# Reordering the last three groups' MLP layers, with freed look-up PSUM banks and a third queue for the final pair loads

A Trainium2 kernel in raw Bass, reviewed for correctness before it was run.

## The reference

~~~python
import numpy as np
import jax
import jax.numpy as jnp
def _softmax(x, axis=-1):
    return jax.nn.softmax(x, axis=axis)
def _gelu(x):
    return jax.nn.gelu(x, approximate=True)
def _silu(x):
    return jax.nn.silu(x)
def _sigmoid(x):
    return jax.nn.sigmoid(x)
def _layernorm(x, axis=-1, eps=1e-05):
    m = jnp.mean(x, axis=axis, keepdims=True)
    v = jnp.var(x, axis=axis, keepdims=True)
    return (x - m) / jnp.sqrt(v + eps)
def _scatter_add(tgt, idx, src, axis=0):
    return tgt.at[idx].add(src)
def _segment_sum(src, seg, n):
    return jax.ops.segment_sum(src, seg, n)
kernel_name = 'mk_dlrm_tower_d1_rec_r8_e22437'
def setup_inputs(seed: int=0):
    np.random.seed(seed)
    _w = jnp.asarray
    def _rec_inputs():
        import jax
        import jax.numpy as jnp
        _tk = jax.random.key(seed)
        ids = jnp.stack([jax.random.randint(jax.random.fold_in(_tk, 200 + f), (2048,), 0, v, jnp.int32) for f, v in enumerate([12500, 12500, 1250, 125000, 12500, 12500, 1250, 12500, 1000, 1000, 1000, 1000, 12500, 1250, 12500, 1000, 1000, 1000, 1000, 1000, 12500, 12500, 1250, 1000, 1000, 1000])], axis=1)
        tbl_0 = 0.05 * jax.random.normal(jax.random.fold_in(_tk, 500 + 0), (12500, 128), jnp.float32)
        tbl_1 = 0.05 * jax.random.normal(jax.random.fold_in(_tk, 500 + 1), (12500, 128), jnp.float32)
        tbl_2 = 0.05 * jax.random.normal(jax.random.fold_in(_tk, 500 + 2), (1250, 128), jnp.float32)
        tbl_3 = 0.05 * jax.random.normal(jax.random.fold_in(_tk, 500 + 3), (125000, 128), jnp.float32)
        tbl_4 = 0.05 * jax.random.normal(jax.random.fold_in(_tk, 500 + 4), (12500, 128), jnp.float32)
        tbl_5 = 0.05 * jax.random.normal(jax.random.fold_in(_tk, 500 + 5), (12500, 128), jnp.float32)
        tbl_6 = 0.05 * jax.random.normal(jax.random.fold_in(_tk, 500 + 6), (1250, 128), jnp.float32)
        tbl_7 = 0.05 * jax.random.normal(jax.random.fold_in(_tk, 500 + 7), (12500, 128), jnp.float32)
        tbl_8 = 0.05 * jax.random.normal(jax.random.fold_in(_tk, 500 + 8), (1000, 128), jnp.float32)
        tbl_9 = 0.05 * jax.random.normal(jax.random.fold_in(_tk, 500 + 9), (1000, 128), jnp.float32)
        tbl_10 = 0.05 * jax.random.normal(jax.random.fold_in(_tk, 500 + 10), (1000, 128), jnp.float32)
        tbl_11 = 0.05 * jax.random.normal(jax.random.fold_in(_tk, 500 + 11), (1000, 128), jnp.float32)
        tbl_12 = 0.05 * jax.random.normal(jax.random.fold_in(_tk, 500 + 12), (12500, 128), jnp.float32)
        tbl_13 = 0.05 * jax.random.normal(jax.random.fold_in(_tk, 500 + 13), (1250, 128), jnp.float32)
        tbl_14 = 0.05 * jax.random.normal(jax.random.fold_in(_tk, 500 + 14), (12500, 128), jnp.float32)
        tbl_15 = 0.05 * jax.random.normal(jax.random.fold_in(_tk, 500 + 15), (1000, 128), jnp.float32)
        tbl_16 = 0.05 * jax.random.normal(jax.random.fold_in(_tk, 500 + 16), (1000, 128), jnp.float32)
        tbl_17 = 0.05 * jax.random.normal(jax.random.fold_in(_tk, 500 + 17), (1000, 128), jnp.float32)
        tbl_18 = 0.05 * jax.random.normal(jax.random.fold_in(_tk, 500 + 18), (1000, 128), jnp.float32)
        tbl_19 = 0.05 * jax.random.normal(jax.random.fold_in(_tk, 500 + 19), (1000, 128), jnp.float32)
        tbl_20 = 0.05 * jax.random.normal(jax.random.fold_in(_tk, 500 + 20), (12500, 128), jnp.float32)
        tbl_21 = 0.05 * jax.random.normal(jax.random.fold_in(_tk, 500 + 21), (12500, 128), jnp.float32)
        tbl_22 = 0.05 * jax.random.normal(jax.random.fold_in(_tk, 500 + 22), (1250, 128), jnp.float32)
        tbl_23 = 0.05 * jax.random.normal(jax.random.fold_in(_tk, 500 + 23), (1000, 128), jnp.float32)
        tbl_24 = 0.05 * jax.random.normal(jax.random.fold_in(_tk, 500 + 24), (1000, 128), jnp.float32)
        tbl_25 = 0.05 * jax.random.normal(jax.random.fold_in(_tk, 500 + 25), (1000, 128), jnp.float32)
        _rk = jax.random.fold_in(_tk, 7)
        r_dense_features = -0.000520686 + 1.00062 * jax.random.normal(jax.random.fold_in(_rk, 101), (2048, 128), jnp.float32)
        W_top1 = 0.0405887 * jax.random.normal(jax.random.fold_in(_tk, 801), (607, 512), jnp.float32)
        W_top2 = 0.0441942 * jax.random.normal(jax.random.fold_in(_tk, 802), (512, 256), jnp.float32)
        W_top3 = 0.0625 * jax.random.normal(jax.random.fold_in(_tk, 803), (256, 1), jnp.float32)
        b_top1 = jnp.zeros((512,), jnp.float32)
        b_top2 = jnp.zeros((256,), jnp.float32)
        return (r_dense_features, ids, tbl_0, tbl_1, tbl_2, tbl_3, tbl_4, tbl_5, tbl_6, tbl_7, tbl_8, tbl_9, tbl_10, tbl_11, tbl_12, tbl_13, tbl_14, tbl_15, tbl_16, tbl_17, tbl_18, tbl_19, tbl_20, tbl_21, tbl_22, tbl_23, tbl_24, tbl_25, W_top1, b_top1, W_top2, b_top2, W_top3)
    r_dense_features, ids, tbl_0, tbl_1, tbl_2, tbl_3, tbl_4, tbl_5, tbl_6, tbl_7, tbl_8, tbl_9, tbl_10, tbl_11, tbl_12, tbl_13, tbl_14, tbl_15, tbl_16, tbl_17, tbl_18, tbl_19, tbl_20, tbl_21, tbl_22, tbl_23, tbl_24, tbl_25, W_top1, b_top1, W_top2, b_top2, W_top3 = _rec_inputs()
    def _L0_rec_setup():
        import jax, jax.numpy as jnp
        import numpy as np
        F = 26
        N = F + 1
        _TRIU_I, _TRIU_J = np.triu_indices(N, k=1)
        key = jax.random.key(seed)
        k1, k2 = jax.random.split(key)
        B, D = (2048, 128)
        dense_features = jax.random.normal(k1, (B, D), dtype=jnp.float32)
        sparse_features = jax.random.normal(k2, (B, F, D), dtype=jnp.float32)
        return {'dense_features': dense_features, 'sparse_features': sparse_features}
    _L0_rec_all = _L0_rec_setup()
    _L0_rec_in = {k: v for k, v in _L0_rec_all.items() if k in ()}
    del _L0_rec_all
    return {'r_dense_features': r_dense_features, 'ids': ids, 'tbl_0': tbl_0, 'tbl_1': tbl_1, 'tbl_2': tbl_2, 'tbl_3': tbl_3, 'tbl_4': tbl_4, 'tbl_5': tbl_5, 'tbl_6': tbl_6, 'tbl_7': tbl_7, 'tbl_8': tbl_8, 'tbl_9': tbl_9, 'tbl_10': tbl_10, 'tbl_11': tbl_11, 'tbl_12': tbl_12, 'tbl_13': tbl_13, 'tbl_14': tbl_14, 'tbl_15': tbl_15, 'tbl_16': tbl_16, 'tbl_17': tbl_17, 'tbl_18': tbl_18, 'tbl_19': tbl_19, 'tbl_20': tbl_20, 'tbl_21': tbl_21, 'tbl_22': tbl_22, 'tbl_23': tbl_23, 'tbl_24': tbl_24, 'tbl_25': tbl_25, 'W_top1': W_top1, 'b_top1': b_top1, 'W_top2': W_top2, 'b_top2': b_top2, 'W_top3': W_top3}
def reference(r_dense_features, ids, tbl_0, tbl_1, tbl_2, tbl_3, tbl_4, tbl_5, tbl_6, tbl_7, tbl_8, tbl_9, tbl_10, tbl_11, tbl_12, tbl_13, tbl_14, tbl_15, tbl_16, tbl_17, tbl_18, tbl_19, tbl_20, tbl_21, tbl_22, tbl_23, tbl_24, tbl_25, W_top1, b_top1, W_top2, b_top2, W_top3):
    import jax
    import jax.numpy as jnp
    def _L0_rec_ref(dense_features, sparse_features):
        import jax, jax.numpy as jnp
        import numpy as np
        F = 26
        N = F + 1
        _TRIU_I, _TRIU_J = np.triu_indices(N, k=1)
        combined = jnp.concatenate([dense_features[:, None, :], sparse_features], axis=1)
        interactions = jnp.einsum('bnd,bmd->bnm', combined, combined)
        interactions_flat = interactions[:, _TRIU_I, _TRIU_J]
        return jnp.concatenate([dense_features, interactions_flat], axis=1)
    e = jnp.stack([tbl_0[ids[:, 0]], tbl_1[ids[:, 1]], tbl_2[ids[:, 2]], tbl_3[ids[:, 3]], tbl_4[ids[:, 4]], tbl_5[ids[:, 5]], tbl_6[ids[:, 6]], tbl_7[ids[:, 7]], tbl_8[ids[:, 8]], tbl_9[ids[:, 9]], tbl_10[ids[:, 10]], tbl_11[ids[:, 11]], tbl_12[ids[:, 12]], tbl_13[ids[:, 13]], tbl_14[ids[:, 14]], tbl_15[ids[:, 15]], tbl_16[ids[:, 16]], tbl_17[ids[:, 17]], tbl_18[ids[:, 18]], tbl_19[ids[:, 19]], tbl_20[ids[:, 20]], tbl_21[ids[:, 21]], tbl_22[ids[:, 22]], tbl_23[ids[:, 23]], tbl_24[ids[:, 24]], tbl_25[ids[:, 25]]], axis=1)
    z = _L0_rec_ref(r_dense_features, e)
    z = z.reshape(z.shape[0], -1)
    h = jnp.concatenate([z, r_dense_features], axis=1)
    h = jnp.maximum(h @ W_top1 + b_top1, 0.0)
    h = jnp.maximum(h @ W_top2 + b_top2, 0.0)
    y = h @ W_top3
    return y
_drawn_inputs = setup_inputs
def setup_inputs(seed=0):
    import zlib
    import numpy as np
    out = dict(_drawn_inputs(seed))
    spreads = {'b_top1': (0.0, 0.1), 'b_top2': (0.0, 0.1)}
    factors = {}
    for name, (base, spread) in spreads.items():
        noise = np.random.default_rng([zlib.crc32(name.encode()), seed]).standard_normal(out[name].shape)
        drawn = base * np.exp(spread * noise) if base else spread * noise
        out[name] = jnp.asarray(drawn.astype(out[name].dtype))
    for name, factor in factors.items():
        out[name] = (out[name] * factor).astype(out[name].dtype)
    return out
~~~

## The kernel before

This version passed the check below.

~~~python
import numpy as np
import concourse.bass as bass
from concourse import mybir
from contextlib import ExitStack
P = 128
D = 128
TABLES = 26
FEATURES = TABLES + 1
LOOKED = [8, 9, 10, 11, 15, 16, 17, 18, 19, 23]
GATHERED = [k for k in range(TABLES) if k not in LOOKED]
ORDER = [0] + [1 + k for k in LOOKED] + [1 + k for k in GATHERED]
LOOKS = len(LOOKED)
LOOK_PAIRS = LOOKS // 2
ID_SLOTS = 5
AHEAD = 6
FIRST_GATHERED = 1 + LOOKS
PARTS = 8
UNIT_OF = 4
UNITS = len(GATHERED) // UNIT_OF
N = 256
TILES = N // P
TURNS = TILES * UNITS
ROW = 32
QUADS = P // ROW
IN_QUAD = N // QUADS
STEPS = 4
IN_STEP = IN_QUAD // STEPS
BLOCK = P // QUADS
RAWS = 3
SPREAD = 112
SHIFTS = (FEATURES - 1) // 2
CHUNK_I = 9
CHUNKS = FEATURES // CHUNK_I
CHUNK_ROWS = CHUNK_I * SHIFTS
WIDTH = FEATURES + SHIFTS
BANK = 512
H1 = 512
H2 = 256
L1 = H1 // P
L2 = H2 // P
def build(nc, dense_t, index_t, look_rows_t, tables, w1_dense, w1_pairs, b1, w2, b2, w3, y):
    fp32, fp32r, int32, int16 = mybir.dt.float32, mybir.dt.float32r, mybir.dt.int32, mybir.dt.int16
    ALU = mybir.AluOpType
    ACT = mybir.ActivationFunctionType
    batch = dense_t.shape[1]
    groups = batch // N
    table_rows = tables[LOOKED[0]].shape[0] // PARTS
    assert batch % N == 0 and all(tables[k].shape[0] == table_rows * PARTS for k in LOOKED)
    assert SPREAD < table_rows <= P and LOOKS % 2 == 0 and len(GATHERED) % UNIT_OF == 0 and FEATURES <= ROW
    assert TURNS == 8 and STEPS == 4 and LOOKS == 10 and AHEAD == 6 and groups > 3
    ctx = ExitStack()
    with ctx:
        def sbuf(name, shape, dt=fp32):
            return ctx.enter_context(nc.sbuf_tensor(name, shape, dt))
        def psum(name, shape):
            return ctx.enter_context(nc.psum_tensor(name, shape, fp32))
        def sem(name):
            return ctx.enter_context(nc.semaphore(name))
        table_high = sbuf("table_high", [P, LOOKS, PARTS, D], fp32r)
        table_low = sbuf("table_low", [P, LOOKS, PARTS, D], fp32r)
        match = [sbuf(f"match{b}", [P, PARTS, N], fp32r) for b in range(2)]
        look_ids = [sbuf(f"look_ids{b}", [P, 2, N], int16) for b in range(ID_SLOTS)]
        row_number = sbuf("row_number", [P, PARTS], int32)
        turned = [sbuf(f"turned{b}", [D, N * FEATURES + ROW - FEATURES]) for b in range(2)]
        rows = [sbuf(f"rows{b}", [P, len(GATHERED), D]) for b in range(2)]
        index = sbuf("index", [P, groups * TILES, len(GATHERED)], int32)
        grams = sbuf("grams", [P, FEATURES, IN_QUAD])
        pairs = sbuf("pairs", [P, 2, CHUNKS, N])
        hidden1 = sbuf("hidden1", [P, L1, N])
        hidden2 = sbuf("hidden2", [P, L2, N])
        dense = sbuf("dense", [D, batch])
        w1_dense_sum = sbuf("w1_dense_sum", [D, H1])
        w1_pairs_sb = sbuf("w1_pairs_sb", [P, CHUNKS, H1])
        w2_sb = sbuf("w2_sb", [P, L1, H2])
        w3_sb = sbuf("w3_sb", [P, L2])
        b1_sb = sbuf("b1_sb", [P, L1])
        b2_sb = sbuf("b2_sb", [P, L2])
        identity = sbuf("identity", [P, P])
        y_row = sbuf("y_row", [1, 2, N])
        raw = [place.rearrange("p a b -> p (a b)")[0:table_rows, 0:PARTS * D]
               for place in (grams[:], pairs[:].rearrange("p h c n -> p (h c) n"), hidden1[:])]
        w1_dense_second = hidden2[:].rearrange("p a b -> p (a b)")
        by_sample = [turned[b][:, 0:N * FEATURES].rearrange("d (n f) -> d n f", f=FEATURES) for b in range(2)]
        scratch = nc.dram_tensor("scratch", (QUADS, ROW, WIDTH, IN_QUAD), fp32).ap()
        look_ps = [psum(f"look_ps{b}", [P, 2, N]) for b in range(2)]
        mid_ps = [psum(f"mid_ps{b}", [P, BANK]) for b in range(3)]
        layer_banks = psum("layer_banks", [P, 2, 2, N])
        layer_ps = [layer_banks[:, b] for b in range(2)]
        raw_ps = layer_banks[:].rearrange("p b h n -> p (b h n)")[0:table_rows]
        row_number_ps = psum("row_number_ps", [P, PARTS])
        first_index_in = sem("first_index_in")
        index_in = sem("index_in")
        look_ids_in = [sem(f"look_ids_in{b}") for b in range(ID_SLOTS)]
        raw_in = [sem(f"raw_in{b}") for b in range(RAWS)]
        dense_in = [sem(f"dense_in{g}") for g in range(groups)]
        w1_dense_in = sem("w1_dense_in")
        weights_in = sem("weights_in")
        gathered = [[sem(f"gathered{b}_{u}") for u in range(UNITS)] for b in range(2)]
        zeroed = sem("zeroed")
        identity_made = sem("identity_made")
        row_numbers_made = sem("row_numbers_made")
        row_numbers_copied = sem("row_numbers_copied")
        pads_zeroed = sem("pads_zeroed")
        tables_high = sem("tables_high")
        raw_copied = sem("raw_copied")
        tables_split = sem("tables_split")
        weights_summed = sem("weights_summed")
        match_ready = sem("match_ready")
        look_done = sem("look_done")
        looked = sem("looked")
        dense_put = sem("dense_put")
        turn_done = sem("turn_done")
        gram_done = sem("gram_done")
        mid_out = sem("mid_out")
        scratch_in = sem("scratch_in")
        pairs_in = sem("pairs_in")
        last_chunk_in = sem("last_chunk_in")
        layer1_done = sem("layer1_done")
        hidden1_ready = sem("hidden1_ready")
        layer2_done = sem("layer2_done")
        hidden2_ready = sem("hidden2_ready")
        layer3_done = sem("layer3_done")
        y_copied = sem("y_copied")
        y_stored = [sem(f"y_stored{b}") for b in range(2)]
        SCRATCH_DMAS = 2 * 16
        PAIRS_DMAS = CHUNKS * QUADS * 16
        WEIGHT_DMAS = 5 * 16
        def after(eng, sem, count):
            if count > 0:
                eng.wait_ge(sem, count)
        def look_number(g, r):
            if g == 0:
                return 2 * r if r < AHEAD else AHEAD + r
            if g == 1 and r < AHEAD:
                return 2 * r + 1
            return LOOKS * g + r
        def pair_number(g, q):
            if g == 0:
                return 2 * q if q < AHEAD // 2 else AHEAD // 2 + q
            if g == 1 and q < AHEAD // 2:
                return 2 * q + 1
            return LOOK_PAIRS * g + q
        def pair_end(number):
            if number < AHEAD:
                return look_number(number % 2, number // 2 * 2 + 1) + 1
            return 2 * number + 2
        PERIOD = TURNS + STEPS
        def turn_number(g, k):
            if g == 0:
                return k
            first = TURNS + PERIOD * (g - 1)
            if k >= STEPS and g + 1 == groups:
                return first + (10, 11, 12, 13)[k - STEPS]
            return first + (2 * k + 1 if k < STEPS else k + STEPS)
        def gram_number(g, k):
            first = TURNS + PERIOD * g
            if g + 1 == groups:
                return first - PERIOD + (8, 9, 14, 15)[k]
            return first + 2 * k
        block = ctx.enter_context(nc.Block())
        def load_pairs(eng, g, c, signal):
            for s in range(QUADS):
                first = s * ROW * WIDTH + c * CHUNK_I * (WIDTH + 1) + 1
                skewed = bass.AP(scratch.tensor, first * IN_QUAD,
                                 [[(WIDTH + 1) * IN_QUAD, CHUNK_I], [IN_QUAD, SHIFTS], [1, IN_QUAD]])
                eng.dma_start(pairs[0:CHUNK_ROWS, g % 2, c, s * IN_QUAD:(s + 1) * IN_QUAD], skewed).then_inc(signal, 16)
        @block.sync
        def _(sp):
            def load_look_ids(g, q):
                number = pair_number(g, q)
                b = number % ID_SLOTS
                if number >= ID_SLOTS:
                    sp.wait_ge(match_ready, pair_end(number - ID_SLOTS))
                sp.dma_start(look_ids[b][:].rearrange("p r n -> p (r n)"),
                             look_rows_t[number:number + 1, :].broadcast_to([P, 2 * N])).then_inc(look_ids_in[b], 16)
            def load_raw(r):
                b = r % RAWS
                rows_of = tables[LOOKED[r]].rearrange("(p c) d -> p (c d)", c=PARTS)
                after(sp, tables_split, r - RAWS + 1)
                sp.dma_start(raw[b][0:SPREAD], rows_of[0:SPREAD]).then_inc(raw_in[b], 16)
                sp.dma_start(raw[b][SPREAD:table_rows], rows_of[SPREAD:table_rows]).then_inc(raw_in[b], 16)
            def load_dense(g):
                sp.dma_start(dense[:, g * N:(g + 1) * N], dense_t[:, g * N:(g + 1) * N]).then_inc(dense_in[g], 16)
            def repack(g):
                sp.wait_ge(mid_out, gram_number(g, STEPS - 1) + 1)
                after(sp, pairs_in, PAIRS_DMAS * g)
                flat = scratch.rearrange("s i j x -> (s i) j x")
                sp.dma_start(flat[:, 0:FEATURES], grams[:]).then_inc(scratch_in, 16)
                sp.dma_start(flat[:, FEATURES:WIDTH], grams[:, 0:SHIFTS]).then_inc(scratch_in, 16)
                sp.wait_ge(scratch_in, SCRATCH_DMAS * (g + 1))
                after(sp, layer1_done, 2 * (g - 1))
                for c in range(CHUNKS if g + 1 < groups else CHUNKS - 1):
                    load_pairs(sp, g, c, pairs_in)
            def store_y(g):
                sp.wait_ge(y_copied, g + 1)
                sp.dma_start(y[:, g * N:(g + 1) * N], y_row[:, g % 2, :]).then_inc(y_stored[g % 2], 16)
            sp.dma_start(index[:, 0], index_t[:, 0:len(GATHERED)]).then_inc(first_index_in, 16)
            load_raw(0)
            load_look_ids(0, 0)
            load_look_ids(1, 0)
            load_raw(1)
            load_raw(2)
            load_look_ids(0, 1)
            load_look_ids(1, 1)
            load_look_ids(0, 2)
            load_raw(3)
            load_raw(4)
            load_look_ids(1, 2)
            load_look_ids(0, 3)
            load_raw(5)
            load_raw(6)
            load_look_ids(0, 4)
            load_raw(7)
            load_look_ids(1, 3)
            load_raw(8)
            load_look_ids(1, 4)
            load_raw(9)
            load_dense(0)
            sp.wait_ge(gram_done, 1)
            load_dense(1)
            load_look_ids(2, 0)
            sp.wait_ge(look_done, look_number(1, 6) + 1)
            sp.dma_start(w1_dense_sum[:], w1_dense[:, 0, :]).then_inc(w1_dense_in, 16)
            load_look_ids(2, 1)
            sp.wait_ge(look_done, look_number(1, 7) + 1)
            sp.dma_start(w1_dense_second, w1_dense[:, 1, :]).then_inc(w1_dense_in, 16)
            load_look_ids(2, 2)
            sp.wait_ge(look_done, look_number(1, 8) + 1)
            sp.dma_start(w1_pairs_sb[0:CHUNK_ROWS], w1_pairs).then_inc(weights_in, 16)
            sp.dma_start(b1_sb[:], b1).then_inc(weights_in, 16)
            sp.wait_ge(look_done, look_number(1, 9) + 1)
            sp.dma_start(w2_sb[:], w2).then_inc(weights_in, 16)
            sp.dma_start(b2_sb[:], b2).then_inc(weights_in, 16)
            sp.dma_start(w3_sb[:], w3).then_inc(weights_in, 16)
            for g in range(1, groups):
                if g + 1 < groups:
                    load_dense(g + 1)
                    load_look_ids(g + 1, 3)
                repack(g - 1)
                if g + 1 < groups:
                    load_look_ids(g + 1, 4)
                if g >= 2 and g + 1 < groups:
                    store_y(g - 2)
                if g + 2 < groups:
                    for q in range(AHEAD // 2):
                        load_look_ids(g + 2, q)
            repack(groups - 1)
            store_y(groups - 3)
            store_y(groups - 2)
            store_y(groups - 1)
            for b in range(2):
                sp.wait_ge(y_stored[b], 16 * (groups // 2))
        @block.gpsimd
        def _(pool):
            nc.gpsimd.iota(row_number[:], pattern=[[1, PARTS]], base=0,
                           channel_multiplier=PARTS).then_inc(row_numbers_made, 1)
            nc.gpsimd.memset(identity[:], 0.0).then_inc(zeroed, 1)
            pool.wait_ge(zeroed, 1)
            nc.gpsimd.affine_select(out=identity[:], in_=identity[:], compare_op=ALU.not_equal, fill=1.0,
                                    base=0, pattern=[[-1, P]], channel_multiplier=1).then_inc(identity_made, 1)
            pool.wait_ge(first_index_in, 16)
            for j in range(groups * TILES):
                if j == 1:
                    pool.wait_ge(index_in, 16)
                for u in range(UNITS):
                    after(pool, turn_done, UNITS * (j - 2) + u + 1)
                    for n in range(UNIT_OF):
                        at = u * UNIT_OF + n
                        pool.indirect_dma_start(
                            out=rows[j % 2][:, at, :], out_offset=None, in_=tables[GATHERED[at]],
                            in_offset=bass.IndirectOffsetOnAxis(ap=index[:, j, at:at + 1], axis=0),
                        ).then_inc(gathered[j % 2][u], 16)
            pool.wait_ge(scratch_in, SCRATCH_DMAS * groups)
            pool.wait_ge(layer1_done, 2 * (groups - 2))
            load_pairs(pool, groups - 1, CHUNKS - 1, last_chunk_in)
        @block.tensor
        def _(pe):
            def look(g, r):
                number, pair = look_number(g, r), pair_number(g, r // 2)
                if g == 0:
                    pe.wait_ge(tables_split, r + 1)
                after(pe, looked, pair - 1)
                pe.wait_ge(match_ready, number + 1)
                for c in range(PARTS):
                    for part in (table_high, table_low):
                        last = nc.tensor.matmul(look_ps[pair % 2][:, r % 2, :], part[0:table_rows, r, c, :],
                                                match[number % 2][0:table_rows, c, :],
                                                start=(c == 0 and part is table_high),
                                                stop=(c == PARTS - 1 and part is table_low))
                last.then_inc(look_done, 1)
            def turn(g, k):
                j, u = g * TILES + k // UNITS, k % UNITS
                number = turn_number(g, k)
                after(pe, mid_out, number - 2)
                pe.wait_ge(gathered[j % 2][u], 16 * UNIT_OF * (j // 2 + 1))
                for n in range(UNIT_OF):
                    last = nc.tensor.transpose(mid_ps[number % 3][:, n * P:(n + 1) * P],
                                               rows[j % 2][:, u * UNIT_OF + n, :], identity[:])
                last.then_inc(turn_done, 1)
            def gram(g, k):
                number = gram_number(g, k)
                if k == 0:
                    pe.wait_ge(mid_out, turn_number(g, TURNS - 1 if g + 1 < groups else UNITS - 1) + 1)
                    pe.wait_ge(looked, pair_number(g, LOOK_PAIRS - 1) + 1)
                    pe.wait_ge(dense_put, g + 1)
                if k == STEPS // TILES and g + 1 == groups:
                    pe.wait_ge(mid_out, turn_number(g, TURNS - 1) + 1)
                after(pe, mid_out, number - 2)
                for i in range(IN_STEP):
                    for s in range(QUADS):
                        x = k * IN_STEP + i
                        n = (x // BLOCK * P + s * BLOCK + x % BLOCK) * FEATURES
                        last = nc.tensor.matmul(
                            mid_ps[number % 3][s * ROW:(s + 1) * ROW, i * FEATURES:(i + 1) * FEATURES],
                            turned[g % 2][:, n:n + ROW], turned[g % 2][:, n:n + FEATURES], start=True, stop=True)
                last.then_inc(gram_done, 1)
            def layer1(g, o):
                if o == 0 and g + 1 < groups:
                    pe.wait_ge(pairs_in, PAIRS_DMAS * (g + 1))
                if o == 0 and g + 1 == groups:
                    pe.wait_ge(pairs_in, PAIRS_DMAS * (g + 1) - QUADS * 16)
                    pe.wait_ge(last_chunk_in, QUADS * 16)
                if o == 2:
                    after(pe, y_copied, g)
                if o == 0:
                    pe.wait_ge(dense_in[g], 16)
                nc.tensor.matmul(layer_ps[o // 2][:, o % 2, :], w1_dense_sum[:, o * P:(o + 1) * P],
                                 dense[:, g * N:(g + 1) * N], start=True, stop=False)
                for c in range(CHUNKS):
                    last = nc.tensor.matmul(layer_ps[o // 2][:, o % 2, :], w1_pairs_sb[0:CHUNK_ROWS, c, o * P:(o + 1) * P],
                                            pairs[0:CHUNK_ROWS, g % 2, c, :], start=False, stop=(c == CHUNKS - 1))
                if o % 2 == 1:
                    last.then_inc(layer1_done, 1)
            def layer2(g):
                pe.wait_ge(hidden1_ready, L1 * (g + 1))
                for o in range(L2):
                    for c in range(L1):
                        last = nc.tensor.matmul(layer_ps[0][:, o, :], w2_sb[:, c, o * P:(o + 1) * P], hidden1[:, c, :],
                                                start=(c == 0), stop=(c == L1 - 1))
                last.then_inc(layer2_done, 1)
            def layer3(g):
                pe.wait_ge(hidden2_ready, L2 * (g + 1))
                for c in range(L2):
                    last = nc.tensor.matmul(layer_ps[1][0:1, 0, :], w3_sb[:, c:c + 1], hidden2[:, c, :],
                                            start=(c == 0), stop=(c == L2 - 1))
                last.then_inc(layer3_done, 1)
            pe.wait_ge(identity_made, 1)
            pe.wait_ge(pads_zeroed, 2)
            for r in range(AHEAD):
                look(0, r)
                look(1, r)
                if r > 0:
                    turn(0, r - 1)
            look(0, 6)
            turn(0, 5)
            look(0, 7)
            turn(0, 6)
            look(0, 8)
            turn(0, 7)
            look(0, 9)
            for g in range(1, groups - 1):
                if g == 2:
                    pe.wait_ge(weights_summed, 1)
                    pe.wait_ge(weights_in, WEIGHT_DMAS)
                gram(g - 1, 0)
                turn(g, 0)
                look(g, 6)
                if g >= 2:
                    layer1(g - 2, 0)
                    layer1(g - 2, 1)
                gram(g - 1, 1)
                turn(g, 1)
                look(g, 7)
                if g >= 2:
                    layer1(g - 2, 2)
                    layer1(g - 2, 3)
                gram(g - 1, 2)
                turn(g, 2)
                look(g, 8)
                if g >= 2:
                    layer2(g - 2)
                gram(g - 1, 3)
                turn(g, 3)
                look(g, 9)
                if g >= 2:
                    layer3(g - 2)
                turn(g, 4)
                look(g + 1, 0)
                look(g + 1, 1)
                turn(g, 5)
                look(g + 1, 2)
                turn(g, 6)
                look(g + 1, 3)
                turn(g, 7)
                look(g + 1, 4)
                look(g + 1, 5)
            g = groups - 1
            for k in range(STEPS):
                gram(g - 1, k)
                turn(g, k)
                look(g, AHEAD + k)
            layer1(g - 2, 0)
            layer1(g - 2, 1)
            gram(g, 0)
            layer1(g - 2, 2)
            gram(g, 1)
            turn(g, 4)
            turn(g, 5)
            turn(g, 6)
            turn(g, 7)
            layer1(g - 2, 3)
            gram(g, 2)
            layer2(g - 2)
            gram(g, 3)
            layer3(g - 2)
            for g in (groups - 2, groups - 1):
                for o in range(L1):
                    layer1(g, o)
                layer2(g)
                layer3(g)
        @block.vector
        def _(dve):
            def matches(g, r):
                number, pair = look_number(g, r), pair_number(g, r // 2)
                b = pair % ID_SLOTS
                if r % 2 == 0:
                    dve.wait_ge(look_ids_in[b], 16 * (pair // ID_SLOTS + 1))
                after(dve, look_done, number - 1)
                shape = [table_rows, PARTS, N]
                nc.vector.tensor_tensor(
                    match[number % 2][0:table_rows],
                    look_ids[b][0:table_rows, r % 2].unsqueeze(1).broadcast_to(shape),
                    row_number_ps[0:table_rows].unsqueeze(2).broadcast_to(shape),
                    ALU.is_equal).then_inc(match_ready, 1)
            def split_low(r):
                dve.wait_ge(tables_high, r + 1)
                dve.wait_ge(raw_copied, r + 1)
                nc.vector.tensor_tensor(table_low[0:table_rows, r].rearrange("p c d -> p (c d)"), raw_ps,
                                        table_high[0:table_rows, r].bitcast(fp32).rearrange("p c d -> p (c d)"),
                                        ALU.subtract).then_inc(tables_split, 1)
            dve.wait_ge(row_numbers_made, 1)
            nc.vector.tensor_copy(row_number_ps[:], row_number[:]).then_inc(row_numbers_copied, 1)
            for b in range(2):
                nc.vector.memset(turned[b][:, N * FEATURES:], 0.0).then_inc(pads_zeroed, 1)
            dve.wait_ge(row_numbers_copied, 1)
            for r in range(LOOKS):
                matches(0, r)
                split_low(r)
                if r < AHEAD:
                    matches(1, r)
            for r in range(AHEAD, LOOKS):
                matches(1, r)
            dve.wait_ge(w1_dense_in, 2 * 16)
            nc.vector.tensor_tensor(w1_dense_sum[:], w1_dense_sum[:], w1_dense_second, ALU.add).then_inc(weights_summed, 1)
            for g in range(2, groups):
                for r in range(LOOKS):
                    matches(g, r)
        @block.scalar
        def _(act):
            def split_high(r):
                act.wait_ge(raw_in[r % RAWS], 2 * 16 * (r // RAWS + 1))
                nc.scalar.copy(table_high[0:table_rows, r].rearrange("p c d -> p (c d)"),
                               raw[r % RAWS]).then_inc(tables_high, 1)
            def copy_raw(r):
                after(act, tables_split, r)
                nc.scalar.copy(raw_ps, raw[r % RAWS]).then_inc(raw_copied, 1)
            def take_look(g, pair):
                number = pair_number(g, pair)
                act.wait_ge(look_done, pair_end(number))
                nc.scalar.copy(by_sample[g % 2][:, :, 1 + 2 * pair:3 + 2 * pair],
                               look_ps[number % 2][:].rearrange("d f n -> d n f")).then_inc(looked, 1)
            def take_turned(g, k):
                tile, u = k // UNITS, k % UNITS
                act.wait_ge(turn_done, TURNS * g + k + 1)
                first = FIRST_GATHERED + u * UNIT_OF
                nc.scalar.copy(by_sample[g % 2][:, tile * P:(tile + 1) * P, first:first + UNIT_OF],
                               mid_ps[turn_number(g, k) % 3][:].rearrange("d (f x) -> d x f", f=UNIT_OF)).then_inc(mid_out, 1)
            def put_dense(g):
                act.wait_ge(dense_in[g], 16)
                nc.scalar.copy(by_sample[g % 2][:, :, 0].rearrange("d (t s x) -> d s t x", t=TILES, s=QUADS),
                               dense[:, g * N:(g + 1) * N].rearrange("d (s t x) -> d s t x", t=TILES, s=QUADS)).then_inc(
                                   dense_put, 1)
            def take_gram(g, k):
                act.wait_ge(gram_done, STEPS * g + k + 1)
                if k == 0:
                    after(act, scratch_in, SCRATCH_DMAS * g)
                nc.scalar.copy(grams[:, :, k * IN_STEP:(k + 1) * IN_STEP],
                               mid_ps[gram_number(g, k) % 3][:, 0:IN_STEP * FEATURES].rearrange(
                                   "p (x j) -> p j x", j=FEATURES)).then_inc(mid_out, 1)
            def relu1(g, half):
                act.wait_ge(layer1_done, 2 * g + half + 1)
                for o in (2 * half, 2 * half + 1):
                    nc.scalar.activation(hidden1[:, o, :], layer_ps[half][:, o % 2, :], ACT.Relu,
                                         bias=b1_sb[:, o:o + 1]).then_inc(hidden1_ready, 1)
            def relu2(g):
                act.wait_ge(layer2_done, g + 1)
                for o in range(L2):
                    nc.scalar.activation(hidden2[:, o, :], layer_ps[0][:, o, :], ACT.Relu,
                                         bias=b2_sb[:, o:o + 1]).then_inc(hidden2_ready, 1)
            def copy_y(g):
                act.wait_ge(layer3_done, g + 1)
                after(act, y_stored[g % 2], 16 * (g // 2))
                nc.scalar.copy(y_row[:, g % 2, :], layer_ps[1][0:1, 0, :]).then_inc(y_copied, 1)
            nc.scalar.dma_start(index[:, 1:].rearrange("p a b -> p (a b)"),
                                index_t[:, len(GATHERED):]).then_inc(index_in, 16)
            for r in range(RAWS):
                split_high(r)
                if r == 0:
                    copy_raw(0)
            for r in range(AHEAD):
                copy_raw(r + 1)
                if r % 2 == 1:
                    take_look(0, r // 2)
                    take_look(1, r // 2)
                split_high(r + RAWS)
                if r > 0:
                    take_turned(0, r - 1)
            copy_raw(7)
            take_turned(0, 5)
            copy_raw(8)
            split_high(9)
            take_look(0, 3)
            copy_raw(9)
            take_turned(0, 6)
            take_turned(0, 7)
            take_look(0, 4)
            put_dense(0)
            act.wait_ge(tables_split, LOOKS)
            for g in range(1, groups - 1):
                if g == 2:
                    act.wait_ge(weights_summed, 1)
                    act.wait_ge(weights_in, WEIGHT_DMAS)
                take_gram(g - 1, 0)
                take_turned(g, 0)
                if g >= 2:
                    relu1(g - 2, 0)
                take_gram(g - 1, 1)
                take_turned(g, 1)
                take_look(g, 3)
                if g >= 2:
                    relu1(g - 2, 1)
                take_gram(g - 1, 2)
                take_turned(g, 2)
                if g >= 2:
                    relu2(g - 2)
                take_gram(g - 1, 3)
                take_turned(g, 3)
                take_look(g, 4)
                if g >= 2:
                    copy_y(g - 2)
                take_turned(g, 4)
                take_look(g + 1, 0)
                take_turned(g, 5)
                put_dense(g)
                take_turned(g, 6)
                take_look(g + 1, 1)
                take_turned(g, 7)
                take_look(g + 1, 2)
            g = groups - 1
            take_gram(g - 1, 0)
            take_turned(g, 0)
            take_gram(g - 1, 1)
            take_turned(g, 1)
            take_look(g, 3)
            take_gram(g - 1, 2)
            take_turned(g, 2)
            put_dense(g)
            take_gram(g - 1, 3)
            take_turned(g, 3)
            take_look(g, 4)
            relu1(g - 2, 0)
            take_gram(g, 0)
            take_gram(g, 1)
            take_turned(g, 4)
            take_turned(g, 5)
            take_turned(g, 6)
            take_turned(g, 7)
            relu1(g - 2, 1)
            take_gram(g, 2)
            relu2(g - 2)
            take_gram(g, 3)
            copy_y(g - 2)
            for g in (groups - 2, groups - 1):
                for half in range(2):
                    relu1(g, half)
                relu2(g)
                copy_y(g)
def kernel(**inputs):
    import concourse.bacc as bacc
    from concourse.bass_utils import run_bass_kernel_spmd
    a = {name: np.ascontiguousarray(value) for name, value in inputs.items()}
    w1, w2, w3 = a["W_top1"], a["W_top2"], a["W_top3"]
    batch = a["ids"].shape[0]
    groups = batch // N
    n_pairs = FEATURES * (FEATURES - 1) // 2
    w1_dense = np.stack([w1[:D], w1[D + n_pairs:]], axis=1)
    row_of = {}
    for i in range(FEATURES):
        for j in range(i + 1, FEATURES):
            row_of[i, j] = D + len(row_of)
    order = []
    for i in range(FEATURES):
        for s in range(1, SHIFTS + 1):
            one, two = ORDER[i], ORDER[(i + s) % FEATURES]
            order.append(row_of[min(one, two), max(one, two)])
    w1_pairs = w1[order].reshape(CHUNKS, CHUNK_ROWS, H1).transpose(1, 0, 2)
    index = a["ids"][:, GATHERED].reshape(batch // P, P, len(GATHERED)).transpose(1, 0, 2).reshape(P, -1)
    low_halves = np.ascontiguousarray(a["ids"]).view(np.int16).reshape(batch, TABLES, -1)[:, :, 0]
    look_rows = low_halves[:, LOOKED].reshape(groups, N, LOOK_PAIRS, 2).transpose(0, 2, 3, 1)
    opening = look_rows[0:2, 0:AHEAD // 2].transpose(1, 0, 2, 3).reshape(-1, 2 * N)
    look_rows = np.concatenate([opening, look_rows[0, AHEAD // 2:].reshape(-1, 2 * N),
                                look_rows[1, AHEAD // 2:].reshape(-1, 2 * N), look_rows[2:].reshape(-1, 2 * N)])
    dense_t = a["r_dense_features"].reshape(groups, TILES, QUADS, BLOCK, D).transpose(4, 0, 2, 1, 3).reshape(D, batch)
    arrays = {
        "dense_t": dense_t, "index": index, "look_rows": look_rows,
        **{f"table{k}": a[f"tbl_{k}"] for k in range(TABLES)},
        "w1_dense": w1_dense, "w1_pairs": w1_pairs, "b1": a["b_top1"].reshape(L1, P).T,
        "w2": w2.reshape(L1, P, H2).transpose(1, 0, 2), "b2": a["b_top2"].reshape(L2, P).T,
        "w3": w3.reshape(L2, P).T,
    }
    arrays = {name: np.ascontiguousarray(v) for name, v in arrays.items()}
    nc = bacc.Bacc("TRN2", target_bir_lowering=False, num_devices=1, dynamic_dma_scratch_size=4096)
    ap = {name: nc.dram_tensor(f"in_{name}", v.shape, mybir.dt.from_np(v.dtype), kind="ExternalInput").ap()
          for name, v in arrays.items()}
    y = nc.dram_tensor("out_y", (1, batch), mybir.dt.float32, kind="ExternalOutput").ap()
    build(nc, ap["dense_t"], ap["index"], ap["look_rows"], [ap[f"table{k}"] for k in range(TABLES)],
          ap["w1_dense"], ap["w1_pairs"], ap["b1"], ap["w2"], ap["b2"], ap["w3"], y)
    result = run_bass_kernel_spmd(nc, [{f"in_{name}": v for name, v in arrays.items()}], core_ids=[0])
    out = result.results[0]["out_y"].reshape(groups, QUADS, TILES, BLOCK)
    return np.ascontiguousarray(out.transpose(0, 2, 1, 3)).reshape(batch, 1)
~~~

## The change

The change shortens the tail of the kernel, where the MLP layers of the last groups used to run one after another. Layer 1 of the second-to-last group is issued before layer 3 of the group ahead of it, and layer 1 of the last group is interleaved with the layers of its predecessor, so that TensorE works while ScalarE applies the activations. To keep outputs apart, the late layer 2 and layer 3 results go to the two look-up PSUM banks, which are idle by then. The middle chunk of the last group's pairs is loaded from the ScalarE queue on its own semaphore, so the three chunks are issued from three engines.

~~~diff
--- before.py
+++ after.py
@@ -113,8 +113,9 @@
         gram_done = sem("gram_done")
         mid_out = sem("mid_out")
         scratch_in = sem("scratch_in")
         pairs_in = sem("pairs_in")
+        middle_chunk_in = sem("middle_chunk_in")
         last_chunk_in = sem("last_chunk_in")
         layer1_done = sem("layer1_done")
         hidden1_ready = sem("hidden1_ready")
         layer2_done = sem("layer2_done")
@@ -156,8 +157,12 @@
             first = TURNS + PERIOD * g
             if g + 1 == groups:
                 return first - PERIOD + (8, 9, 14, 15)[k]
             return first + 2 * k
+        def layer2_ps(g):
+            return look_ps[0] if g + 2 >= groups else layer_ps[0]
+        def layer3_ps(g):
+            return (look_ps[1] if g + 3 >= groups else layer_ps[1])[0:1, 0, :]
         block = ctx.enter_context(nc.Block())
         def load_pairs(eng, g, c, signal):
             for s in range(QUADS):
                 first = s * ROW * WIDTH + c * CHUNK_I * (WIDTH + 1) + 1
@@ -188,9 +193,9 @@
                 sp.dma_start(flat[:, 0:FEATURES], grams[:]).then_inc(scratch_in, 16)
                 sp.dma_start(flat[:, FEATURES:WIDTH], grams[:, 0:SHIFTS]).then_inc(scratch_in, 16)
                 sp.wait_ge(scratch_in, SCRATCH_DMAS * (g + 1))
                 after(sp, layer1_done, 2 * (g - 1))
-                for c in range(CHUNKS if g + 1 < groups else CHUNKS - 1):
+                for c in range(CHUNKS if g + 1 < groups else 1):
                     load_pairs(sp, g, c, pairs_in)
             def store_y(g):
                 sp.wait_ge(y_copied, g + 1)
                 sp.dma_start(y[:, g * N:(g + 1) * N], y_row[:, g % 2, :]).then_inc(y_stored[g % 2], 16)
@@ -317,11 +322,12 @@
             def layer1(g, o):
                 if o == 0 and g + 1 < groups:
                     pe.wait_ge(pairs_in, PAIRS_DMAS * (g + 1))
                 if o == 0 and g + 1 == groups:
-                    pe.wait_ge(pairs_in, PAIRS_DMAS * (g + 1) - QUADS * 16)
+                    pe.wait_ge(pairs_in, PAIRS_DMAS * (g + 1) - 2 * QUADS * 16)
+                    pe.wait_ge(middle_chunk_in, QUADS * 16)
                     pe.wait_ge(last_chunk_in, QUADS * 16)
-                if o == 2:
+                if o == 2 and g + 2 < groups:
                     after(pe, y_copied, g)
                 if o == 0:
                     pe.wait_ge(dense_in[g], 16)
                 nc.tensor.matmul(layer_ps[o // 2][:, o % 2, :], w1_dense_sum[:, o * P:(o + 1) * P],
@@ -334,15 +340,17 @@
             def layer2(g):
                 pe.wait_ge(hidden1_ready, L1 * (g + 1))
                 for o in range(L2):
                     for c in range(L1):
-                        last = nc.tensor.matmul(layer_ps[0][:, o, :], w2_sb[:, c, o * P:(o + 1) * P], hidden1[:, c, :],
+                        last = nc.tensor.matmul(layer2_ps(g)[:, o, :], w2_sb[:, c, o * P:(o + 1) * P], hidden1[:, c, :],
                                                 start=(c == 0), stop=(c == L1 - 1))
                 last.then_inc(layer2_done, 1)
             def layer3(g):
                 pe.wait_ge(hidden2_ready, L2 * (g + 1))
+                if g + 2 >= groups:
+                    pe.wait_ge(y_copied, g)
                 for c in range(L2):
-                    last = nc.tensor.matmul(layer_ps[1][0:1, 0, :], w3_sb[:, c:c + 1], hidden2[:, c, :],
+                    last = nc.tensor.matmul(layer3_ps(g), w3_sb[:, c:c + 1], hidden2[:, c, :],
                                             start=(c == 0), stop=(c == L2 - 1))
                 last.then_inc(layer3_done, 1)
             pe.wait_ge(identity_made, 1)
             pe.wait_ge(pads_zeroed, 2)
@@ -411,14 +419,19 @@
             layer1(g - 2, 3)
             gram(g, 2)
             layer2(g - 2)
             gram(g, 3)
+            for o in range(L1):
+                layer1(g - 1, o)
             layer3(g - 2)
-            for g in (groups - 2, groups - 1):
-                for o in range(L1):
-                    layer1(g, o)
-                layer2(g)
-                layer3(g)
+            layer2(g - 1)
+            layer1(g, 0)
+            layer1(g, 1)
+            layer3(g - 1)
+            layer1(g, 2)
+            layer1(g, 3)
+            layer2(g)
+            layer3(g)
         @block.vector
         def _(dve):
             def matches(g, r):
                 number, pair = look_number(g, r), pair_number(g, r // 2)
@@ -494,14 +507,14 @@
                                          bias=b1_sb[:, o:o + 1]).then_inc(hidden1_ready, 1)
             def relu2(g):
                 act.wait_ge(layer2_done, g + 1)
                 for o in range(L2):
-                    nc.scalar.activation(hidden2[:, o, :], layer_ps[0][:, o, :], ACT.Relu,
+                    nc.scalar.activation(hidden2[:, o, :], layer2_ps(g)[:, o, :], ACT.Relu,
                                          bias=b2_sb[:, o:o + 1]).then_inc(hidden2_ready, 1)
             def copy_y(g):
                 act.wait_ge(layer3_done, g + 1)
                 after(act, y_stored[g % 2], 16 * (g // 2))
-                nc.scalar.copy(y_row[:, g % 2, :], layer_ps[1][0:1, 0, :]).then_inc(y_copied, 1)
+                nc.scalar.copy(y_row[:, g % 2, :], layer3_ps(g)).then_inc(y_copied, 1)
             nc.scalar.dma_start(index[:, 1:].rearrange("p a b -> p (a b)"),
                                 index_t[:, len(GATHERED):]).then_inc(index_in, 16)
             for r in range(RAWS):
                 split_high(r)
@@ -578,14 +591,20 @@
             relu1(g - 2, 1)
             take_gram(g, 2)
             relu2(g - 2)
             take_gram(g, 3)
+            relu1(g - 1, 0)
+            relu1(g - 1, 1)
             copy_y(g - 2)
-            for g in (groups - 2, groups - 1):
-                for half in range(2):
-                    relu1(g, half)
-                relu2(g)
-                copy_y(g)
+            act.wait_ge(scratch_in, SCRATCH_DMAS * groups)
+            act.wait_ge(layer1_done, 2 * (groups - 2))
+            load_pairs(act, groups - 1, 1, middle_chunk_in)
+            relu2(g - 1)
+            relu1(g, 0)
+            copy_y(g - 1)
+            relu1(g, 1)
+            relu2(g)
+            copy_y(g)
 def kernel(**inputs):
     import concourse.bacc as bacc
     from concourse.bass_utils import run_bass_kernel_spmd
     a = {name: np.ascontiguousarray(value) for name, value in inputs.items()}
~~~

## The check

The check is the build for the chip, then a run in the instruction-level simulator with its race detector on. The run must end, and the outputs must be finite and agree with the reference within bounds. The ways it can end:

A. it passes
B. a data race: two accesses to the same memory (SBUF, PSUM or DRAM) that nothing orders, a PSUM bank conflict among them
C. a semaphore race: a wait that different increments can meet, or an increment or clear that is not ordered with a wait and can change what the wait sees
D. deadlock or hang: instructions wait on each other for ever, whether the build finds the cycle, the simulator stops, or the run times out
E. NaN or inf turns up in an output or on the way
F. wrong values: finite, but they differ from the reference by more than the check allows
G. a read of memory that was never written or still holds another tile's data, or an access out of bounds
H. the build refuses the kernel: no space, an operand or instruction that the hardware rules do not allow, or a check of the builder such as low-precision accumulation
I. the chip stops the program with an error

## The review, before the run

With batch 2048 and `N = 256`, `groups` is 8, so the tail runs with g = 7.

New PE order: `layer2(5)`, `gram(7,3)`, `layer1(6,0..3)`, `layer3(5)`, `layer2(6)`, `layer1(7,0..1)`, `layer3(6)`, `layer1(7,2..3)`, `layer2(7)`, `layer3(7)`.

New ACT order: `relu2(5)`, `take_gram(7,3)`, `relu1(6,0..1)`, `copy_y(5)`, the middle-chunk load, `relu2(6)`, `relu1(7,0)`, `copy_y(6)`, `relu1(7,1)`, `relu2(7)`, `copy_y(7)`.

**layer_ps[0], the riskiest.** `layer2_ps(g)` selects `look_ps[0]` only when `g + 2 >= groups`, that is for g = 6 and 7. For g = 5 it returns `layer_ps[0]`. So `layer2(5)` writes `layer_ps[0]` and `relu2(5)` on ACT reads it.

The next writer of that bank is `layer1(6,0)`. Before the change, `layer3(5)` stood between them, and its `pe.wait_ge(hidden2_ready, L2 * (g + 1))` (12) proved that `relu2(5)` had finished. Now `layer3(5)` comes after all four `layer1(6,o)`.

The waits that remain ahead of `layer1(6,0)` are these:
- `gram(7,3)` has number 80 + 15 = 95 and waits for `mid_out` >= 93. That is met after `take_turned(7,6)` (number 92). On ACT, `take_turned(7,7)`, `relu1(5,1)`, `take_gram(7,2)` and only then `relu2(5)` follow.
- `pairs_in` >= 192·7 = 1344 is filled by `repack(6)`. That needs `mid_out` >= 87, `layer1_done` >= 10 and earlier DMAs, none of which follows `relu2(5)`. The preceding `store_y(4)` needs only `y_copied` >= 5.
- `dense_in[6]` is an early load.
- `layer2(5)` waits for `hidden1_ready` 24, which covers `relu1(5)` only.

No path orders the ACT read in `relu2(5)` before the PE write in `layer1(6,0)` or `layer1(6,1)`. The 64 small matmuls of `gram(7,3)` will probably hide it in time, but elapsed time is not an order. The Trainium skill's page "PSUM — Partial Sum Buffer" says that a TensorE write and a ScalarE read on one bank and quadrant at once are a collision, so the byte halves do not matter either.

**layer_ps[1].** `layer1(5,2)` still waits for `y_copied` 5. `layer3_ps` moves group 5 to `look_ps[1]`. `relu1(5,1)` is covered by `layer2(5)`. Dropping the `y_copied` wait for g >= 6 is therefore safe.

**layer1(7).** `layer2(6)` waits for `hidden1_ready` 28, so both halves of `relu1(6)` are done before `layer1(7,0)`. Safe.

**look_ps.** The last look pairs are numbers 38 and 39. `gram(7,0)` waits for `looked` >= 40, so both banks are free. `layer2(7)` follows `layer3(6)`, which waits for `hidden2_ready` 14, so `relu2(6)` is done. `layer3(6)` and `layer3(7)` wait for `y_copied` 6 and 7. Safe.

**hidden1 and hidden2.** `relu1(6,0)` needs `layer1_done` 13, produced after `layer2(5)` on PE. `relu1(7,0)` needs 15, after `layer2(6)`. `relu2(6)` needs `layer2_done` 7, after `layer3(5)`. `relu2(7)` comes after `layer3(6)`. Safe.

**Pair loads.** `pairs_in` totals 1344 + 64 = 1408, equal to 1536 − 128. `middle_chunk_in` and `last_chunk_in` get 64 each on their own semaphores. The ACT load waits for `scratch_in` 256 and `layer1_done` 12, so `layer1(5)` has released that half of `pairs`. Chunk 0 of group 7 is issued only after `pairs_in` 1344, so it cannot meet group 6's wait.

**Deadlock.** `copy_y(5)` needs `layer3(5)`, which needs `relu2(5)`, earlier on ACT. ACT's `scratch_in` wait needs `repack(7)`, which needs `mid_out` 96, already given by ACT. `copy_y(7)` needs `store_y(5)`, which follows `repack(7)`. No cycle.

**Build and numerics.** No new SBUF or PSUM allocation is made, PSUM still holds eight banks, and the shapes of the replaced outputs match. The arithmetic is unchanged.

The least trusted place is `layer2_ps` for group 5 together with `layer1(g - 1, o)` ahead of `layer3(g - 2)`. A threshold of `g + 3 >= groups`, as in `layer3_ps`, or a `hidden2_ready` wait before `layer1(6,0)` would close it.

A 8%, B 85%, C 1%, D 2%, E 0.5%, F 2%, G 0.5%, H 0.5%, I 0.5%.
Forecast: B

## The result

The version failed with a data race.

~~~text
PsumBankConflict: PSUM bank conflict (core 0): PE WRITE(layer_banks) and the earlier Activation READ(layer_banks) both use PSUM bank 5, partitions 0-31, and nothing orders them: the earlier instruction is Activation instruction #205 and engine PE is only synchronized with Activation instructions through #202. Two engines may not access one 2048-byte PSUM bank within the same 32-partition quadrant at the same time, reads included and whether or not their bytes overlap (here partitions 0-127 on Activation and 0-127 on PE): the bank is one single-ported RAM per partition and the hardware does not arbitrate. On trn2 the NEFF runs to completion and NRT reports TRAINIUM_NC_ERROR_TYPE_PSUM_COLLISION (NRT_EXEC_COMPLETED_WITH_ERR, code 1004), a colliding read can return corrupted data and a colliding Activation or DVE write is mostly dropped; measured for every pairing of a PE write, an Activation read or write and a DVE read or write in one block, clean across quadrants and across banks. Order the two with a semaphore wait, or put them on different banks. (neuron-cc's scheduler fences such pairs, in a pass concourse does not run; Tile serializes the accesses to each PSUM bank.)
Prior Instruction I-5994 : ACT Activation out=[dt.float32@hidden2_set+256:[[512, 128], [1, 256]]] in=[dt.float32@layer_banks_set+256:[[1024, 128], [1, 256]], dt.float32@b2_sb_set+1:[[2, 128], [1, 1]], 1, 0] func=ActivationFunctionType.Relu  update:S[hidden2_ready]++1
Current Instruction I-5288 :  PE Matmult wait:S[dense_in6]>=16 out=[dt.float32@layer_banks_set:[[1024, 128], [1, 256]]] in=[dt.float32@dense_set+1536:[[2048, 128], [1, 256]], dt.float32@w1_dense_sum_set:[[512, 128], [1, 128]]] start_tensor_calc=True stop_tensor_calc=False tile_size=(128, 128) tile_position=(0, 0) 
~~~

## The repair

A later version passed the same check. Against the failing version:

~~~diff
--- before.py
+++ after.py
@@ -420,6 +420,7 @@
             gram(g, 2)
             layer2(g - 2)
             gram(g, 3)
+            pe.wait_ge(hidden2_ready, L2 * (g - 1))
             for o in range(L1):
                 layer1(g - 1, o)
             layer3(g - 2)
~~~

## Why

**The fault.** `layer2_ps(g)` returns `look_ps[0] if g + 2 >= groups else layer_ps[0]`. With eight groups, only groups 6 and 7 move to the look-up bank. Group 5, the first group of the tail (`g - 2` with g = 7), stays in `layer_ps[0]`. TensorE writes that bank in `layer2(5)`, and ScalarE reads it in `relu2(5)`.

The next TensorE writer of the bank is `layer1(6, 0)`. In the old order `layer3(g - 2)` stood ahead of it, and its `pe.wait_ge(hidden2_ready, L2 * (g + 1))` (12 for group 5) was the only thing proving `relu2(5)` complete before that write. The change puts `for o in range(L1): layer1(g - 1, o)` ahead of `layer3(g - 2)`, so the wait comes after the writes it used to protect.

**The message, counted out.**
- The matmul reads `dense_set+1536`, and 1536 = 6 · 256. It waits for `dense_in6`, and its weights start at column 0, so it is the dense matmul of `layer1(6, 0)`.
- The ScalarE read uses `b2_sb_set+1` and `layer_banks_set+256`. It is the second activation of a `relu2` that still reads `layer_ps[0]`.
- ScalarE runs the two activations of `relu1(5, 1)`, then `take_gram(7, 2)`, then the two of `relu2(5)`. If the last of these is #205, the second activation of `relu1(5, 1)` is #202.
- #202 is what TensorE knows through `layer2(5)`, whose `pe.wait_ge(hidden1_ready, L1 * (g + 1))` asks for 24. That agrees with "only synchronized with Activation instructions through #202".

The other waits on TensorE before `layer1(6, 0)` prove nothing later. `gram(7, 2)` waits for `mid_out` 94, which is `take_turned(7, 7)`. `gram(7, 3)` waits for 93. `pairs_in` 1344 is filled by `repack(6)`, which does not depend on `relu2(5)`.

The reported pair touches different halves of the bank: the write is at offset 0 and the read at +256. By the code the first activation of `relu2(5)` reads the same half that `layer1(6, 0)` writes, and `layer1(6, 1)` writes the half that the second reads. So overlapping bytes were unordered too.

**The repair.** The one added line, `pe.wait_ge(hidden2_ready, L2 * (g - 1))`, asks for 2 · 6 = 12 with g = 7. `relu2` adds two per group in ScalarE order, so 12 is exactly the completion of the second activation of `relu2(5)`. Both reads of bank 5 are then finished before `layer1(6, 0)` or `layer1(6, 1)` writes.

This is a real ordering edge, so it cures the fault. It cannot deadlock: `relu2(5)` needs `layer2_done` 6 from `layer2(5)`, which is earlier in TensorE's order. It stands after `gram(g, 3)`, so `relu2(5)` may still overlap those matmuls.

The following had no part in the fault, and the passing version keeps them unchanged:
- the third load queue and `middle_chunk_in`;
- `layer3_ps`, the `y_copied` waits, and the interleaving of groups 6 and 7.

**Not settled.** No run shows wrong output values or how close in time the two accesses came. The cost of the new wait is not shown. Moving group 5 out with `g + 3 >= groups` in `layer2_ps` would also separate the accesses by the code, but was not run.

## On a chip

Yes, if the two accesses coincide: the tool message and the Trainium skill's page "PSUM — Partial Sum Buffer" say that a TensorE write against a ScalarE read in one bank and quadrant raises a collision error (1004). The message says that a colliding read can return corrupted data, and the page that colliding readers mostly get wrong data. By the code, a late `relu2(5)` could also read values that `layer1(6, 0)` or `layer1(6, 1)` had already replaced. Whether the 64 matmuls of `gram(7, 3)` hide it in practice is shown by nothing above.

## The review in hindsight

The review named the bank, both instructions and the cause, and chose the right letter. The deciding step was to ask what the old position of `layer3(5)` had been providing: its wait "(12) proved that `relu2(5)` had finished. Now `layer3(5)` comes after all four `layer1(6,o)`." It then listed the waits left on TensorE and found that none reached `relu2(5)`. It also refused to count elapsed time as an order: "The 64 small matmuls of `gram(7,3)` will probably hide it in time, but elapsed time is not an order."

Its second suggested cure, "a `hidden2_ready` wait before `layer1(6,0)`", is the repair that was made.

One small gap: the list of remaining waits gives `gram(7,3)` and its `mid_out` 93 but omits the stronger wait in `gram(7,2)`, `pe.wait_ge(mid_out, turn_number(g, TURNS - 1) + 1)`, which is 94. That covers `take_turned(7,7)`, still well before `relu2(5)`, so the conclusion stands.

## What to carry to other kernels

When instructions are reordered on one engine, list every wait that the moved step carried and ask which later writes relied on it; a wait written for one operand (`hidden2`) can be the only guard of a PSUM bank. When outputs are moved to other banks from some trip on, check the last trip that still uses the old bank against the first new writer of it. Check PSUM by bank and quadrant between engines, since two engines' reads and writes of different halves of one bank and quadrant still conflict when nothing orders them.
